# A change to a kernel

A Trainium2 kernel in Tile. Each change is traced through the code before it is run; then its result is given, and at the end why.

## The inputs

The reference program's inputs, by name, type and shape:

~~~text
x: float32 [2, 512, 256]
ctx_1024: float32 [2, 1024, 256]
mask_BxS2_if0: int32 [2, 1024]
g_xattn: float32 [4]
g_ffn: float32 [4]
L0_xattn_Wk: float32 [256, 256]
L0_xattn_bk: float32 [256]
L0_xattn_Wv: float32 [256, 256]
L0_xattn_bv: float32 [256]
L0_xattn_Wq: float32 [256, 256]
L0_xattn_bq: float32 [256]
L0_xattn_Woff: float32 [80, 256]
L0_xattn_boff: float32 [80]
L0_xattn_Wo: float32 [256, 256]
L0_xattn_bo: float32 [256]
L0_ffn_rhs: float32 [256, 256]
L1_xattn_Wq: float32 [16, 256, 8]
L1_xattn_Wk: float32 [16, 256, 8]
L1_xattn_Wv: float32 [16, 256, 8]
L1_xattn_Wo: float32 [128, 256]
L1_ffn_Wg: float32 [256, 8]
L1_ffn_bg: float32 [8]
L1_ffn_W1: float32 [8, 256, 1024]
L1_ffn_W2: float32 [8, 1024, 256]
L2_xattn_Wq: float32 [256, 256]
L2_xattn_bq: float32 [256]
L2_xattn_Wk: float32 [256, 256]
L2_xattn_bk: float32 [256]
L2_xattn_Wv: float32 [256, 256]
L2_xattn_bv: float32 [256]
L2_xattn_Wo: float32 [256, 256]
L2_xattn_bo: float32 [256]
L2_ffn_w1_w: float32 [1024, 256]
L2_ffn_w1_s: float32 [1024]
L2_ffn_w2_w: float32 [1024, 256]
L2_ffn_w2_s: float32 [1024]
L2_ffn_h1_w: float32 [1024, 1024]
L2_ffn_h1_s: float32 [1024]
L2_ffn_h2_w: float32 [1024, 1024]
L2_ffn_h2_s: float32 [1024]
L2_ffn_w3_w: float32 [256, 1024]
L2_ffn_w3_s: float32 [256]
L3_xattn_Wq: float32 [256, 32]
L3_xattn_bq: float32 [32]
L3_xattn_Wk: float32 [256, 32]
L3_xattn_bk: float32 [32]
L3_xattn_Wv: float32 [256, 32]
L3_xattn_bv: float32 [32]
L3_xattn_Wo: float32 [32, 256]
L3_xattn_bo: float32 [256]
L3_ffn_W_r: float32 [256, 256]
L3_ffn_W_k: float32 [256, 256]
L3_ffn_W_v: float32 [256, 256]
L3_ffn_mu_r: float32 [256]
L3_ffn_mu_k: float32 [256]
~~~

## The kernel

This version passes the check below. Parts that the changes do not touch are left out, as marked.

~~~python
from contextlib import ExitStack
import numpy as np
import concourse.bacc as bacc
import concourse.bass as bass
import concourse.tile as tile
from concourse import mybir
from concourse.bass import ts
from concourse.bass_utils import run_bass_kernel_spmd
from concourse.masks import make_identity
from concourse._compat import with_exitstack
F32 = mybir.dt.float32
I32 = mybir.dt.int32
BF16 = mybir.dt.bfloat16
AF = mybir.ActivationFunctionType
ALU = mybir.AluOpType
AX = mybir.AxisListType
P = 128
B, S, D = 2, 512, 256
M = 1024
T = B * S
NB = T // P
BPB = S // P
DC = D // P
NH0, NK, HD0 = 16, 5, 16
NSMP = NH0 * NK
# ... lines 26 to 31 stand in the diff
    "g": 8, "bq0": 256, "boff": 80, "bo0": 256, "bg": 8,
    "bv2": 512, "bo2": 256, "w3s": 256, "bv3": 256, "bo3": 256,
}
COLS = {
    "bk0": 2, "bv0": 2, "bq0": 2, "heads": 64, "bk1": 4, "bq2": 4, "bk2": 4, "w1s": 8, "w2s": 8, "h1s": 8, "h2s": 8,
    "bq3": 2, "bk3": 2, "mur": 2, "muk": 2,
}
def _offsets(sizes):
    at, out = 0, {}
    for name, n in sizes.items():
        out[name] = slice(at, at + n)
        at += n
    return out, at
ROW_AT, NROW = _offsets(ROWS)
COL_AT, NCOL = _offsets(COLS)
def ts_(i, n):
    return slice(i * n, (i + 1) * n)
def _bc(ap, shape):
    return ap.broadcast_to(shape)
class _Net:
    def __init__(self, ctx: ExitStack, tc: tile.TileContext, d, out):
        self.tc, self.nc, self.d, self.out = tc, tc.nc, d, out
        pool = lambda name, bufs, **k: ctx.enter_context(tc.tile_pool(name=name, bufs=bufs, **k))
        self.const = pool("const", 1)
        self.ctx = ctx
        self.hp = pool("hp", 1)
        self.wk = pool("wk", 2)
        self.sm = pool("sm", 3)
        self.pss = pool("pss", 2, space=bass.MemoryType.PSUM)
        self.ps1 = pool("ps1", 4, space=bass.MemoryType.PSUM)
        self.dram = pool("dram", 1, space=bass.MemoryType.DRAM)
        self.flip = 0
    def after_layer_0(self):
        self.big = self.ctx.enter_context(self.tc.tile_pool(name="big", bufs=1))
    def wide(self, name):
        return lambda shape: self.big.tile(shape, F32, tag="wide", name=name, bufs=4)
    def copy(self, out, in_):
        self.flip ^= 1
        if self.flip:
            self.nc.scalar.copy(out, in_)
        else:
            self.nc.vector.tensor_copy(out, in_)
    def row(self, name):
        return self.rows[:, ROW_AT[name]]
# ... lines 76 to 81 left out
    def setup(self):
        nc, d = self.nc, self.d
        self.x = self.const.tile([P, NB, D], F32, name="x")
        xv = d["x"].rearrange("(n p) f -> p n f", p=P)
        self.ctxT = self.const.tile([P, DC, B, M + 1], F32, name="ctxT")
        for dc in range(DC):
            nc.sync.dma_start(
                self.ctxT[:, dc, :, :M], d["ctxT"][ts(dc, P)].rearrange("p (b m) -> p b m", b=B)
            )
        self.rows = self.const.tile([P, NROW], F32, name="rows")
        nc.scalar.dma_start(self.rows, d["rows"].partition_broadcast(P))
        self.cols = self.const.tile([P, NCOL], F32, name="cols")
        nc.scalar.dma_start(self.cols, d["cols"])
        for b in range(B):
            nc.scalar.dma_start(self.x[:, ts(b, BPB)], xv[:, ts(b, BPB)])
        nc.vector.memset(self.ctxT[:, :, :, M : M + 1], 0.0)
        self.ident = self.const.tile([P, P], F32, name="ident")
        make_identity(nc, self.ident)
        self.identb = self.const.tile([P, P], BF16, name="identb")
        nc.vector.tensor_copy(self.identb, self.ident)
        self.ones = self.const.tile([P, P], F32, name="ones")
        nc.vector.memset(self.ones, 1.0)
        self.tg = self.const.tile([P, 8], F32, name="tg")
        nc.scalar.activation(self.tg, self.row("g"), AF.Tanh)
    def statistics(self):
        nc = self.nc
        st = self.sm.tile([P, NB, 6], F32, tag="st", name="st")
        mv = self.sm.tile([P, NB, 2], F32, tag="mv", name="mv")
        for n in range(NB):
            nc.vector.bn_stats(st[:, n, :], self.x[:, n, :])
            nc.vector.bn_aggr(mv[:, n, :], st[:, n, :])
        rs = self.sm.tile([P, NB], F32, tag="rs", name="rs")
        nc.vector.tensor_scalar(rs, mv[:, :, 1], LN_EPS, None, ALU.add)
        nc.scalar.activation(rs, rs, AF.Sqrt)
        nc.vector.reciprocal(rs, rs)
        return mv[:, :, 0], rs
    def normalized(self, n, stats):
        mean, rs = stats
        h = self.wk.tile([P, D], F32, tag="h", name="h", bufs=2)
        self.nc.vector.tensor_scalar(
            h, self.x[:, n, :], mean[:, n : n + 1], rs[:, n : n + 1], ALU.subtract, ALU.mult
        )
        return h
    def norm_transposed(self):
        stats = self.statistics()
        hT = self.hp.tile([P, DC, T], F32, tag="hT", name="hT")
        for n2 in range(NB // 2):
            tp = self.ps1.tile([P, DC, 2, P], F32, tag="one", name="tp")
            for k in range(2):
                h = self.normalized(2 * n2 + k, stats)
                for dc in range(DC):
                    self.nc.tensor.transpose(tp[:, dc, k, :], h[:, ts(dc, P)], self.ident)
            self.copy(hT[:, :, ts(n2, 2 * P)], tp.rearrange("p c k t -> p c (k t)"))
        return hT
    def residual(self, n, ps, gate, bias=None):
        nc = self.nc
        if bias is not None:
            t = self.wk.tile([P, D], F32, tag="res", name="res")
            nc.vector.tensor_tensor(t, ps, self.row(bias), ALU.add)
            ps = t
        nc.vector.scalar_tensor_tensor(
            self.x[:, n, :], ps, self.tg[:, gate : gate + 1], self.x[:, n, :], ALU.mult, ALU.add
        )
    def project_out(self, n, o, width, w, gate, bank, bias=None):
# ... lines 146 to 148 left out
        tp = bank(DC * P).rearrange("p (c t) -> p c t", c=DC)
        for c in range(ncc):
            nc.tensor.transpose(tp[:cp, c, :], o[:, c * cp : (c + 1) * cp], self.ident)
        oT = self.wk.tile([P, DC, P], F32, tag="oT", name="oT")
        self.copy(oT[:cp, :ncc, :], tp[:cp, :ncc, :])
        ps = bank(D)
# ... lines 155 to 159 left out
    def sampled_attention(self):
        nc, tc = self.nc, self.tc
        with ExitStack() as ctx:
            lp = ctx.enter_context(tc.tile_pool(name="l0", bufs=1))
# ... lines 164 to 168 left out
            hT = self.norm_transposed()
            with tc.tile_pool(name="l0w", bufs=1) as wp:
                self.window_attention(wp, hT, wq, m, bad)
            flag = nc.values_load(bad[0:1, 0:1], min_val=0, max_val=1)
# ... lines 173 to 175 left out
                ps = self.ps1.tile([P, D], F32, tag="one", name="pso0")
# ... lines 177 to 182 left out
    def window_attention(self, lp, hT, wq, m, bad):
        nc, tc = self.nc, self.tc
        W = 8
        wk = self.weight("wkT0", D, D, lp, "wk")
        wv = self.weight("wvT0", D, D, lp, "wv")
# ... lines 188 to 193 left out
        edge = self.ps1.tile([P, 2, DC, B, 7], F32, tag="one", name="edge")
        for i, (to, w, bias) in enumerate(((KW, wk, "bk0"), (VW, wv, "bv0"))):
            for c in range(DC):
                for b in range(B):
                    ps = self.ps1.tile([P, S], F32, tag="one", name="pkv")
# ... lines 199 to 221 left out
            ps = self.pss.tile([P, T], F32, tag="sc", name="pqT")
# ... lines 223 to 232 left out
        for b in range(B):
            ps = [self.ps1.tile([P, S], F32, tag="one", name=f"ps0{w4}") for w4 in range(2)]
            for c in range(DC):
                for w4 in range(2):
                    pr = [lp.tile([P, 2, S], F32, tag="pr", bufs=5, name="pr") for _ in range(2)]
# ... lines 238 to 250 left out
        with tc.tile_pool(name="loc", bufs=1) as tp:
# ... lines 252 to 254 left out
        by_token = [
            self.pss.tile([P, BPB, 2, 4, 32], F32, tag="sc", name="s0") for _ in range(B)
# ... lines 257 to 266 left out
        for b in range(B):
            self.window_weights(lp, b, by_token[b], hat, A)
            tp = self.ps1.tile([P, BPB, P], F32, tag="one", name="tpA")
# ... lines 270 to 274 left out
        for b in range(B):
            for c in range(DC):
                acc = self.ps1.tile([P, S], F32, tag="one", name="acc")
                for t in range(4):
                    odd, r0 = t // 2, 2 * (t % 2)
                    pw = self.pss.tile([P, 2, S], F32, tag="sc", name="pw0")
# ... lines 281 to 286 left out
                    pv = lp.tile([P, 2, S], F32, tag="pr", bufs=5, name="pv0")
# ... lines 288 to 299 left out
    def outside(self, lp, m, pos, bad):
        nc = self.nc
        NS = NB * NSMP
# ... lines 303 to 318 left out
        ps = self.ps1.tile([P, 1], F32, tag="one", name="pcnt")
        nc.tensor.matmul(ps, lhsT=self.ones, rhs=cnt, start=True, stop=True)
        nc.vector.tensor_scalar(bad, ps, float(P * NS), None, ALU.is_lt)
    def hats(self, lp, m, pos):
        nc = self.nc
        NS = NB * NSMP
# ... lines 325 to 327 left out
        nc.scalar.activation(hat, hat, AF.Relu, bias=self.ones[:, 0:1], scale=-1.0)
# ... lines 329 to 336 left out
    def window_weights(self, lp, b, s, hat, A):
        nc = self.nc
        N5 = BPB * NSMP
        sh = [P, BPB, NH0, NK]
        dims = lambda x: x.rearrange("p (n h k) -> p n h k", h=NH0, k=NK)
        new = lambda name, n: lp.tile([P, n], F32, tag=name, name=name, bufs=2)
        h = [dims(hat[:, j, b * N5 : (b + 1) * N5]) for j in range(4)]
        sc, t = new("sc0", N5), new("sc1", N5)
        sw = s.rearrange("p n a w h -> p n (a w) h")
        for j in range(4):
            to = sc if j == 0 else t
# ... lines 348 to 353 left out
        mx = new("mx0", N5 // NK)
        flat = [P, N5 // NK, NK]
        nc.vector.tensor_reduce(mx, by_head(sc), AX.X, ALU.max)
        nc.vector.tensor_tensor(by_head(sc), by_head(sc), _bc(mx.unsqueeze(2), flat), ALU.subtract)
        nc.scalar.activation(sc, sc, AF.Exp, scale=0.5 * HD0**-0.5)
# ... lines 359 to 369 left out
    def gathered_attention(self, hT, wq, m):
        nc, tc = self.nc, self.tc
        with ExitStack() as ctx:
            lp = ctx.enter_context(tc.tile_pool(name="l0g", bufs=1))
# ... lines 374 to 378 left out
            for b in range(B):
                for j in range(M // P):
                    ps = self.pss.tile([P, 2, 512], F32, tag="sc", name="pkv")
# ... lines 382 to 390 left out
                    kv = lp.tile([P, NH0, 2, 32], F32, tag="kv", bufs=2, name="kv")
# ... lines 392 to 404 left out
                ps = self.ps1.tile([P, D], F32, tag="one", name="pq")
# ... lines 406 to 412 left out
            HB = NH0 // 2
            HS = HB * NK
            for n in range(NB):
                o = lp.tile([P, D], F32, tag="o", name="o0", bufs=2)
                for hb in range(2):
                    g = lp.tile([P, HS, 64], F32, tag="g", name="g", bufs=2)
                    c0 = n * NSMP + hb * HS
                    for c in range(HS):
                        nc.gpsimd.indirect_dma_start(
                            out=g[:, c, :],
                            out_offset=None,
                            in_=table[:, :],
                            in_offset=bass.IndirectOffsetOnAxis(
# ... lines 426 to 432 left out
                tp = self.ps1.tile([P, DC, P], F32, tag="one", name="tpg")
# ... lines 434 to 436 left out
    def locations(self, lp, tp, qT, woff, m):
        nc, d = self.nc, self.d
        NS = NB * NSMP
# ... lines 440 to 445 left out
        pm = self.ps1.tile([P, B], F32, tag="one", name="pm")
# ... lines 447 to 455 left out
        nc.gpsimd.iota(
            ii, pattern=[[0, B], [P, BPB], [0, NH0], [1, NK]], base=-(NK + 1) // 2,
            channel_multiplier=1,
# ... lines 459 to 463 left out
            ps = self.ps1.tile([P, NSMP], F32, tag="one", name="poff")
# ... lines 465 to 489 left out
        for b in range(B):
            sl = ts(b, NS // B)
            q = tp.tile([P, NS // B], F32, tag="lq", bufs=2, name="q2")
# ... lines 493 to 496 left out
        nc.vector.tensor_scalar(m, m, float(M) / float(M - 1), -0.5, ALU.mult, ALU.add)
        return pos
    def neighbours(self, tp, m):
        nc = self.nc
        NS = NB * NSMP
        row = tp.tile([P, NS], F32, name="row")
        nc.vector.tensor_scalar(row, m, -0.5, MAGIC, ALU.add, ALU.add)
        nc.vector.tensor_scalar(row, row, MAGIC, 0.0, ALU.subtract, ALU.max)
        nc.vector.tensor_scalar(row, row, float(M - 2), None, ALU.min)
        nc.vector.tensor_tensor(m, m, row, ALU.subtract)
        wa = tp.tile([P, NS], F32, name="wa")
        wb = tp.tile([P, NS], F32, name="wb")
        for w, at in ((wa, 0.0), (wb, -1.0)):
# ... lines 510 to 513 left out
        bi = tp.tile([P, NS], I32, tag="lt", bufs=2, name="bi")
        nc.gpsimd.iota(
            bi, pattern=[[M * NH0, B], [0, BPB], [1, NH0], [0, NK]], base=0, channel_multiplier=0
        )
        bf = tp.tile([P, NS], F32, tag="lt", bufs=2, name="bf")
        nc.vector.tensor_copy(bf, bi)
        idx = tp.tile([P, NS], I32, name="idx")
        nc.vector.scalar_tensor_tensor(idx, row, float(NH0), bf, ALU.mult, ALU.add)
        return wa, wb, idx
    def sampled_block(self, l2, g, wa, wb, q, o, HB, HS):
        nc = self.nc
        kv = l2.tile([P, HS, 32], F32, tag="kvi", name="kvi")
        kw = l2.tile([P, HS, 32], F32, tag="kwi", name="kwi")
        sh = [P, HS, 32]
        nc.vector.tensor_tensor(kv, g[:, :, 0:32], _bc(wa.unsqueeze(2), sh), ALU.mult)
        nc.vector.tensor_tensor(kw, g[:, :, 32:64], _bc(wb.unsqueeze(2), sh), ALU.mult)
        nc.vector.tensor_tensor(kv, kv, kw, ALU.add)
        pr = l2.tile([P, HB, NK, HD0], F32, tag="pr", name="pr")
        nc.vector.tensor_tensor(
            pr,
            kv[:, :, 0:HD0].rearrange("p (h k) f -> p h k f", k=NK),
            _bc(q.rearrange("p (h f) -> p h f", f=HD0).unsqueeze(2), [P, HB, NK, HD0]),
            ALU.mult,
        )
        sc = self.sm.tile([P, HB, NK], F32, tag="sc0", name="sc0")
        nc.vector.tensor_reduce(sc, pr, AX.X, ALU.add)
        mx = self.sm.tile([P, HB], F32, tag="mx0", name="mx0")
        nc.vector.tensor_reduce(mx, sc, AX.X, ALU.max)
        nc.vector.tensor_tensor(sc, sc, _bc(mx.unsqueeze(2), [P, HB, NK]), ALU.subtract)
        nc.scalar.activation(sc, sc, AF.Exp, scale=HD0**-0.5)
        nc.vector.tensor_reduce(mx, sc, AX.X, ALU.add)
        nc.vector.reciprocal(mx, mx)
        nc.vector.tensor_tensor(sc, sc, _bc(mx.unsqueeze(2), [P, HB, NK]), ALU.mult)
        nc.vector.tensor_tensor(
            pr.rearrange("p h k f -> p (h k) f"),
            kv[:, :, HD0:32],
            _bc(sc.rearrange("p h k -> p (h k)").unsqueeze(2), [P, HS, HD0]),
            ALU.mult,
        )
        nc.vector.tensor_reduce(
            o.rearrange("p (h f) -> p h f", f=HD0),
            pr.rearrange("p h k f -> p h f k"),
            AX.X,
            ALU.add,
        )
    def int8_ffn(self, gate):
        nc = self.nc
        with ExitStack():
            lp = lambda shape, dt, name: self.big.tile(shape, dt, tag="e", name=name, bufs=4)
            rT = self.weight("rhsT", D, D, self.big, "q")
            am = self.sm.tile([P, DC], F32, tag="am", name="am")
            nc.vector.tensor_reduce(am, rT, AX.X, ALU.max, apply_absolute_value=True)
            nc.vector.tensor_scalar(am, am, 1e-12, None, ALU.max)
            ra = self.sm.tile([P, DC], F32, tag="ra", name="ra")
            nc.vector.tensor_scalar(ra, am, 1.0 / 127.0, None, ALU.mult)
            rr = self.sm.tile([P, DC], F32, tag="rr", name="rr")
# ... lines 570 to 573 left out
            tp = self.ps1.tile([P, DC, D], BF16, tag="one", name="tpr")
            for c in range(DC):
                for k in range(DC):
                    nc.tensor.transpose(tp[:, k, ts(c, P)], rq[:, c, ts(k, P)], self.identb)
            rw = lp([P, DC, D], BF16, "rw")
            nc.vector.tensor_copy(rw, tp)
            dg = lp([P, DC, P], F32, "dg")
            ps = self.ps1.tile([P, D], F32, tag="one", name="prs")
            for c in range(DC):
                nc.vector.tensor_scalar(dg[:, c, :], self.ident, ra[:, c : c + 1], None, ALU.mult)
                nc.tensor.matmul(
                    ps[:, ts(c, P)], lhsT=self.ones, rhs=dg[:, c, :], start=True, stop=True
                )
            rsb = lp([P, D], F32, "rsb")
            nc.vector.tensor_copy(rsb, ps)
            stats = self.statistics()
            for n in range(NB):
                h = self.normalized(n, stats)
                la = self.sm.tile([P, 1], F32, tag="la", name="la")
                nc.vector.tensor_reduce(la, h, AX.X, ALU.max, apply_absolute_value=True)
                nc.vector.tensor_scalar(la, la, 1e-12, 1.0 / 127.0, ALU.max, ALU.mult)
                lr = self.sm.tile([P, 1], F32, tag="lr", name="lr")
                nc.vector.reciprocal(lr, la)
                hq = self.wk.tile([P, D], BF16, tag="hq", name="hq")
                self.quantize(hq, h, lr)
# ... lines 599 to 605 stand in the diff
                    nc.tensor.matmul(
                        ps, lhsT=hqT[:, c, :], rhs=rw[:, c, :], start=(c == 0), stop=(c == DC - 1)
                    )
                t = self.wk.tile([P, D], F32, tag="res", name="ti8")
                nc.vector.scalar_tensor_tensor(
                    t, ps, la, rsb, ALU.mult, ALU.mult
                )
                self.residual(n, t, gate)
    def quantize(self, out, in_, inv):
        nc = self.nc
        t = self.wk.tile([P, D], F32, tag="qt", name="qt")
        nc.vector.tensor_scalar(t, in_, inv, MAGIC, ALU.mult, ALU.add)
        nc.vector.tensor_scalar(out, t, MAGIC, None, ALU.subtract)
    def keys_values(self, name, H, HD, bv=None):
        nc = self.nc
        G = H // 4
# ... lines 622 to 627 stand in the diff
                ps = self.pss.tile([P, M], F32, tag="sc", name="pk")
                for dc in range(DC):
                    for t in range(2):
                        nc.tensor.matmul(
                            ps[:, ts(t, 512)], lhsT=wk[:, dc, ts(c, P)],
                            rhs=self.ctxT[:, dc, b, ts(t, 512)],
                            start=(dc == 0), stop=(dc == DC - 1),
                        )
# ... lines 636 to 659 stand in the diff
        HV = H * HD
        G = H // 4
        rows = min(HV, P)
        nch = HV // rows
        wq = self.weight(f"{name}_wq", D, G * P, self.wk, "wproj")
        wo = self.wk.tile([P, DC, D], F32, tag="wo", name="wo", bufs=1)
        nc.sync.dma_start(
            wo[:rows, :nch, :], self.d[f"{name}_wo"].rearrange("(c p) n -> p c n", c=nch)
        )
        hT = self.norm_transposed()
        QT = self.big.tile([P, G, T], F32, tag="q", name="QT")
        for c in range(G):
            ps = self.pss.tile([P, T], F32, tag="sc", name="pQ")
            for dc in range(DC):
                for t in range(2):
                    nc.tensor.matmul(
                        ps[:, ts(t, 512)], lhsT=wq[:, dc, ts(c, P)], rhs=hT[:, dc, ts(t, 512)],
                        start=(dc == 0), stop=(dc == DC - 1),
                    )
            if bq is not None:
# ... lines 680 to 682 left out
            else:
                self.copy(QT[:, c, :], ps)
        nms = [
            self.sm.tile([P, BPB, 4, 32], F32, tag=f"nms{k}", name=f"nms{k}", bufs=1)
# ... lines 687 to 690 left out
        groups = [(b, g) for b in range(B) for g in range(G)]
        N = len(groups)
        NU = 4 * BPB
# ... lines 694 to 696 left out
        banks = [self.ps1.tile([P, S], F32, tag="one", name=f"bank{k}") for k in range(4)]
# ... lines 698 to 700 left out
        def largest(u):
# ... lines 702 to 704 left out
            if s == 0:
                part[n] = self.sm.tile([P, BPB, 2, 4], F32, tag="part", name="part", bufs=2)
            sc = self.pss.tile([P, 2, 512], F32, tag="sc", name="scores")
            for i in range(2):
                r = 32 * (2 * pair + i)
                nc.tensor.matmul(
                    sc[:, i, :], lhsT=QT[r : r + 32, g, (b * BPB + k) * P : (b * BPB + k + 1) * P],
                    rhs=KT[g][r : r + 32, b, ts(half, 512)], start=True, stop=True,
                )
            nc.vector.tensor_reduce(
                part[n][:, k, half, 2 * pair : 2 * pair + 2], sc, AX.X, ALU.max, negate=True
            )
        def augment(n):
            b, g = groups[n]
            nm = nms[n % 2]
            nc.vector.tensor_tensor(
                nm[:, :, :, HD], part[n][:, :, 0, :], part[n][:, :, 1, :], ALU.min
            )
            tp = bank(S)
            for k in range(BPB):
                nc.tensor.transpose(
                    tp[:, ts(k, P)], nm[:, k].rearrange("p h f -> p (h f)"), self.ident
                )
            qa = self.wk.tile([P, S], F32, tag="qa", name="qa")
            nc.vector.tensor_tensor(qa, tp, QT[:, g, ts(b, S)], ALU.add)
            augmented[n] = qa
# ... lines 731 to 739 left out
        def values(n, j, e):
            b, g = groups[n]
            po = bank(S)
            for h in range(4):
                nc.tensor.matmul(
                    po[32 * h : 32 * h + 32, :], lhsT=V[b][:, j, ts(4 * g + h, 32)],
                    rhs=e[:, h, :], start=True, stop=True,
                )
            if j == 0:
                part["oT"] = self.big.tile([P, S], F32, tag="avT", name="avT", bufs=2)
                nc.scalar.copy(part["oT"], po)
            else:
                t = self.big.tile([P, S], F32, tag="avj", name="avj", bufs=2)
                nc.scalar.copy(t, po)
                nc.gpsimd.tensor_tensor(part["oT"], part["oT"], t, ALU.add)
        def divided(n):
            b, g = groups[n]
            oT = part["oT"]
            if g == 0:
                out[b] = self.wk.tile([P, BPB, HV], F32, tag="o4", name="o4", bufs=1)
            tp = bank(BPB * P).rearrange("p (k h f) -> p k h f", k=BPB, h=4)
            for k in range(BPB):
                nc.tensor.transpose(
                    tp[:, k].rearrange("p h f -> p (h f)"), oT[:, ts(k, P)], self.ident
                )
            rc = self.sm.tile([P, BPB, 4], F32, tag="rc", name="rc", bufs=2)
            nc.vector.reciprocal(rc, tp[:, :, :, HD])
            nc.vector.tensor_tensor(
                out[b][:, :, 4 * HD * g : 4 * HD * (g + 1)].rearrange(
                    "p k (h f) -> p k h f", f=HD
                ),
                tp[:, :, :, :HD],
                _bc(rc.unsqueeze(3), [P, BPB, 4, HD]),
                ALU.mult,
            )
        def finished(b, k):
            self.project_out(b * BPB + k, out[b][:, k, :], HV, wo, gate, bank, bo)
# ... lines 777 to 783 left out
        def up_to(u):
            nonlocal ahead
            while ahead < min(u, N * NU):
                largest(ahead)
                ahead += 1
                if ahead % NU == 0:
                    later.append([2, augment, ahead // NU - 1])
                yield
        for _ in up_to(LEAD):
            run_later()
        for n in range(N):
            for s in range(NU):
                run_later()
                for _ in up_to(n * NU + s + 1 + LEAD):
                    pass
                j = s // 2
                if s % 2 == 0:
                    e = self.big.tile([P, 4, S], F32, tag="e", name="e", bufs=4)
                for h in (2, 3) if s % 2 == 0 else (0, 1):
                    exponentials(n, j, h, e)
                if s % 2 == 1:
                    later.append([LAG, values, n, j, e])
                    if s == NU - 1:
                        later.append([LAG + 2, divided, n])
                        b, g = groups[n]
                        if g == G - 1:
                            for k in range(BPB):
# ... lines 811 to 817 stand in the diff
            w1 = self.wide("w1e")([P, DC, HID])
            nc.sync.dma_start(w1, d["W1"][e].rearrange("(c p) n -> p c n", p=P))
            w2 = self.wide("w2e")([P, HC, D])
# ... lines 821 to 827 stand in the diff
                nc.tensor.matmul(
                    ps[:, n, :], lhsT=hT[:, dc, ts(n, P)], rhs=wg[:, dc, :],
# ... lines 830 to 836 stand in the diff
        nc.vector.tensor_tensor(p, p, _bc(r.unsqueeze(2), sh), ALU.subtract)
        nc.scalar.activation(p, p, AF.Exp)
# ... lines 839 to 891 stand in the diff
        w2 = self.weight("w2T", D, HID, self.big, "wide", bufs=4)
        hT = self.norm_transposed()
        def pairs(name):
            t = [
                self.big.tile([P, 2, T], F32, tag="e", name=f"{name}{k}", bufs=4)
                for k in range(HC // 2)
            ]
            return lambda c, at: t[c // 2][:, c % 2, at]
        def halves(name):
            t = [self.big.tile([P, HC, 512], F32, tag=f"v{k}", name=f"{name}{k}") for k in range(2)]
            return lambda c, at: t[at.start // 512][:, c, at.start % 512 : at.start % 512 + at.stop - at.start]
        h1 = pairs("hid1")
        for oc in range(HC):
            pa = self.pss.tile([P, T], F32, tag="sc", name="pa")
            pb = self.pss.tile([P, T], F32, tag="sc", name="pb")
            for ps, w in ((pa, w1), (pb, w2)):
                for dc in range(DC):
                    for t in range(2):
                        nc.tensor.matmul(
                            ps[:, ts(t, 512)], lhsT=w[:, dc, ts(oc, P)], rhs=hT[:, dc, ts(t, 512)],
                            start=(dc == 0), stop=(dc == DC - 1),
                        )
            si = self.wk.tile([P, T], F32, tag="e", name="si")
            nc.scalar.activation(si, pa, AF.Silu, scale=self.col("w1s")[:, oc : oc + 1])
            for t in range(2):
                nc.vector.scalar_tensor_tensor(
                    h1(oc, ts_(t, 512)), pb[:, ts(t, 512)], self.col("w2s")[:, oc : oc + 1],
# ... lines 919 to 921 left out
        self.gelu_layer("h1T", "h1s", h1, h2)
        h3 = pairs("hid3")
        self.gelu_layer("h2T", "h2s", h2, h3)
        w3 = self.weight("w3T", HID, D, self.big, "wide", bufs=4)
        for n in range(NB):
            ps = self.ps1.tile([P, D], F32, tag="one", name="pw3")
            for c in range(HC):
                nc.tensor.matmul(
                    ps, lhsT=h3(c, ts_(n, P)), rhs=w3[:, c, :], start=(c == 0), stop=(c == HC - 1)
                )
            t = self.wk.tile([P, D], F32, tag="res", name="tw3")
            nc.vector.tensor_tensor(t, ps, self.row("w3s"), ALU.mult)
            self.residual(n, t, gate)
    def gelu_layer(self, name, scale, src, dst):
        nc = self.nc
        OW = 2 * P
        for og in range(HID // OW):
            w = self.wide("wg_h")([P, HC, OW])
# ... lines 940 to 942 left out
            for k in range(2):
                oc = 2 * og + k
                ps = self.pss.tile([P, T], F32, tag="sc", name="pg")
                for c in range(HC):
                    for t in range(2):
                        nc.tensor.matmul(
                            ps[:, ts(t, 512)], lhsT=w[:, c, ts(k, P)], rhs=src(c, ts_(t, 512)),
                            start=(c == 0), stop=(c == HC - 1),
# ... lines 951 to 956 left out
    def channel_mix_ffn(self, gate, done):
        nc = self.nc
        wr = self.weight("wrT", D, D, self.big, "wide", bufs=4)
        wkk = self.weight("wkT", D, D, self.big, "wide", bufs=4)
        wv = self.weight("wvT", D, D, self.big, "wide", bufs=4)
        om = self.sm.tile([P, 2 * DC], F32, tag="om", name="om", bufs=1)
        nc.vector.tensor_scalar(om[:, :DC], self.col("mur"), -1.0, 1.0, ALU.mult, ALU.add)
        nc.vector.tensor_scalar(om[:, DC:], self.col("muk"), -1.0, 1.0, ALU.mult, ALU.add)
        hT = self.norm_transposed()
        mixed = []
        for i, (mu, tag) in enumerate((("mur", "v0"), ("muk", "v1"))):
            m = self.big.tile([P, DC, B, S], F32, tag=tag, name=f"mix_{mu}")
            for dc in range(DC):
                h = hT[:, dc, :].rearrange("p (b s) -> p b s", b=B)
# ... lines 971 to 978 left out
            mixed.append(m.rearrange("p c b s -> p c (b s)"))
        xr, xk = mixed
        kT = self.big.tile([P, DC, T], F32, tag="q", name="kact")
        for ec in range(DC):
            ps = self.pss.tile([P, T], F32, tag="sc", name="pkm")
# ... lines 984 to 988 left out
                    )
            rl = self.wk.tile([P, T], F32, tag="e", name="rl")
            nc.scalar.activation(rl, ps, AF.Relu)
            nc.vector.tensor_tensor(kT[:, ec, :], rl, rl, ALU.mult)
        for n in range(NB):
            pr = self.ps1.tile([P, D], F32, tag="one", name="pr3")
            pv = self.ps1.tile([P, D], F32, tag="one", name="pv3")
            for ps, a, w in ((pr, xr, wr), (pv, kT, wv)):
                for dc in range(DC):
                    nc.tensor.matmul(
                        ps, lhsT=a[:, dc, ts(n, P)], rhs=w[:, dc, :],
                        start=(dc == 0), stop=(dc == DC - 1),
                    )
            sg = self.wk.tile([P, D], F32, tag="res", name="sg")
            nc.scalar.activation(sg, pr, AF.Sigmoid)
            nc.vector.tensor_tensor(sg, sg, pv, ALU.mult)
            self.residual(n, sg, gate)
            done(n)
# ... lines 1007 to 1019 stand in the diff
        scale = float(np.float32(1.0) / np.sqrt(np.float32(32.0)))
        self.attention("l3", *kv, 8, 4, scale, 3, "bq3", "bo3")
        self.channel_mix_ffn(
            7, lambda n: self.nc.sync.dma_start(ov[:, n, :], self.x[:, n, :])
        )
@with_exitstack
def flamingo_kernel(ctx: ExitStack, tc: tile.TileContext, d, out):
    _Net(ctx, tc, d, out).run()
def _by_32(w, heads, behind=0.0):
    hd = w.shape[-1] // heads
    out = np.zeros((*w.shape[:-1], heads, 32), w.dtype)
    out[..., :hd] = w.reshape(*w.shape[:-1], heads, hd)
    out[..., hd] = behind
    return out.reshape(*w.shape[:-1], heads * 32)
def _layout(i):
    i = {k: np.asarray(v) for k, v in i.items()}
    by_head = lambda w: w.transpose(1, 0, 2).reshape(D, -1)
    pair = lambda k, v: np.stack(
        [k.reshape(*k.shape[:-1], 16, 16), v.reshape(*v.shape[:-1], 16, 16)], axis=-2
    ).reshape(*k.shape[:-1], 512)
    d = {
        "x": i["x"].reshape(T, D),
        "ctxT": i["ctx_1024"].transpose(2, 0, 1).reshape(D, B * M),
        "mask": i["mask_BxS2_if0"],
        "wkvT0": pair(i["L0_xattn_Wk"].T, i["L0_xattn_Wv"].T),
        "wkT0": i["L0_xattn_Wk"].T,
        "wvT0": i["L0_xattn_Wv"].T,
        "wqT0": i["L0_xattn_Wq"].T,
        "woffT0": i["L0_xattn_Woff"].T,
        "woT0": i["L0_xattn_Wo"].T,
        "rhsT": i["L0_ffn_rhs"].T,
# ... lines 1051 to 1054 left out
        "wg": i["L1_ffn_Wg"],
        "W1": i["L1_ffn_W1"],
        "W2": i["L1_ffn_W2"],
        "w1T": i["L2_ffn_w1_w"].T,
        "w2T": i["L2_ffn_w2_w"].T,
        "h1T": i["L2_ffn_h1_w"].T,
        "h2T": i["L2_ffn_h2_w"].T,
        "w3T": i["L2_ffn_w3_w"].T,
        "wrT": i["L3_ffn_W_r"].T,
        "wkT": i["L3_ffn_W_k"].T,
        "wvT": i["L3_ffn_W_v"].T,
    }
    for name, heads in (("l2", 16), ("l3", 8)):
# ... lines 1068 to 1072 left out
    rows = {
# ... lines 1074 to 1076 left out
        "bv2": _by_32(i["L2_xattn_bv"], 16, 1.0), "bo2": i["L2_xattn_bo"],
        "w3s": i["L2_ffn_w3_s"], "bv3": _by_32(i["L3_xattn_bv"], 8, 1.0), "bo3": i["L3_xattn_bo"],
    }
    d["rows"] = np.concatenate([rows[k] for k in ROWS])
# ... lines 1081 to 1089 left out
    cols = {k: v.reshape(-1, P).T for k, v in cols.items()}
    p = np.arange(P)
    head = 8 * np.arange(DC)[:, None] + p // HD0
    cols["heads"] = (head.T[:, :, None] == np.arange(32)).astype(np.float32).reshape(P, -1)
    own = (p % NH0)[:, None, None, None] == head[None, None]
    odd = (p // NH0 % 2)[:, None, None, None] == np.arange(2)[None, :, None, None]
    d["spread"] = (own & odd).astype(np.float32).reshape(P, -1)
    d["bkv"] = pair(i["L0_xattn_bk"], i["L0_xattn_bv"])
    d["cols"] = np.concatenate([cols[k] for k in COLS], axis=1)
    return {k: np.ascontiguousarray(v) for k, v in d.items()}
def kernel(**inputs):
# ... lines 1101 to 1103 left out
    d = {
        k: nc.dram_tensor(
            f"in_{k}", v.shape, mybir.dt.from_np(v.dtype), kind="ExternalInput"
# ... lines 1107 to 1109 left out
    out = nc.dram_tensor("out", (T, D), F32, kind="ExternalOutput").ap()
# ... lines 1111 to 1113 left out
    return r.results[0]["out"].reshape(B, S, D)
~~~

## The check

Each version is built for the chip and then run in the instruction-level simulator with its race detector on. The run must end, and the outputs must be finite and agree with the reference within bounds. A version can fail by a data race, a semaphore race, a deadlock, NaN or inf, wrong values, a read of memory that it has not written, or a refusal by the build. The simulator fills memory that was never written with NaN and refuses most reads of bytes that still belong to an earlier tile. Tile gives a tile its slot at its first write; tiles of one tag take their slots in the order in which the code first writes them, while other ready work may be reordered; a deadlock over slots is found when the kernel is built. The race detector takes semaphore waits and drains, with what follows from them, as order. Queue order serves between TensorE's matmuls and transposes, except in the row-tile case below; on another engine it does not order a compute instruction's write after an earlier compute instruction's read, whatever the distance. It also counts as data races, when nothing orders them, two engines on one PSUM bank and 32-partition quadrant, reads included; two matmuls from different row tiles of one tiling mode into one bank and quadrant; and two Pool instructions in which different Q7 cores both read or both write the same 16 partitions, the cores being counted from each operand's start partition. A wait on an engine's compute instruction covers its earlier compute instructions. Most reads of SBUF or PSUM bytes last written under another tensor's name are refused, padding included.

## Change 1, to the kernel above

~~~diff
--- before.py
+++ after.py
@@ -26,6 +26,8 @@
 HID = 1024
 HC = HID // P
 NE = 8
+CAP = 192
+HCAP = CAP // 2
 LN_EPS = 1e-5
 MAGIC = 12582912.0
 ROWS = {
@@ -599,7 +601,7 @@
                 tp = self.ps1.tile([P, DC, P], BF16, tag="one", name="tpq")
                 for c in range(DC):
                     nc.tensor.transpose(tp[:, c, :], hq[:, ts(c, P)], self.identb)
-                hqT = self.wk.tile([P, DC, P], BF16, tag="hqT", name="hqT")
+                hqT = self.wk.tile([P, DC, P], BF16, tag="oT", name="hqT")
                 self.copy(hqT, tp)
                 ps = self.ps1.tile([P, D], F32, tag="one", name="pi8")
                 for c in range(DC):
@@ -622,6 +624,24 @@
         bk = self.col(f"bk{name[1]}")
         wk = self.weight(f"{name}_wk", D, G * P, self.wk, "wproj")
         wv = self.weight(f"{name}_wv", D, H * 32, self.wk, "wproj")
+        V = []
+        for b in range(B):
+            v = self.big.tile([P, M // P, H * 32], F32, tag=f"v{b}", name=f"V{b}")
+            V.append(v)
+            for j in range(M // P):
+                ps = self.ps1.tile([P, H * 32], F32, tag="one", name="pv")
+                for dc in range(DC):
+                    nc.tensor.matmul(
+                        ps, lhsT=self.ctxT[:, dc, b, ts(j, P)], rhs=wv[:, dc, :],
+                        start=(dc == 0), stop=(dc == DC - 1),
+                    )
+                if bv is not None:
+                    nc.vector.tensor_tensor(v[:, j, :], ps, self.row(bv), ALU.add)
+                else:
+                    self.copy(v[:, j, :], ps)
+            if bv is None:
+                ones = v.rearrange("p j (h f) -> p j h f", f=32)[:, :, :, HD]
+                nc.gpsimd.memset(ones, 1.0)
         KT = [self.wide("KT")([P, B, M]) for _ in range(G)]
         for c in range(G):
             for b in range(B):
@@ -636,24 +656,6 @@
                 nc.scalar.activation(
                     KT[c][:, b, :], ps, AF.Identity, bias=bk[:, c : c + 1]
                 )
-        V = []
-        for b in range(B):
-            v = self.big.tile([P, M // P, H * 32], F32, tag=f"v{b}", name=f"V{b}")
-            V.append(v)
-            for j in range(M // P):
-                ps = self.ps1.tile([P, H * 32], F32, tag="one", name="pv")
-                for dc in range(DC):
-                    nc.tensor.matmul(
-                        ps, lhsT=self.ctxT[:, dc, b, ts(j, P)], rhs=wv[:, dc, :],
-                        start=(dc == 0), stop=(dc == DC - 1),
-                    )
-                if bv is not None:
-                    nc.vector.tensor_tensor(v[:, j, :], ps, self.row(bv), ALU.add)
-                else:
-                    self.copy(v[:, j, :], ps)
-            if bv is None:
-                ones = v.rearrange("p j (h f) -> p j h f", f=32)[:, :, :, HD]
-                nc.gpsimd.memset(ones, 1.0)
         return KT, V
     def attention(self, name, KT, V, H, HD, scale, gate, bq=None, bo=None):
         nc = self.nc
@@ -811,7 +813,7 @@
                                 later.append([LAG + 5 + 2 * k, finished, b, k])
         while later:
             run_later()
-    def moe_ffn(self, gate):
+    def moe_ffn(self, gate, meanwhile):
         nc, d = self.nc, self.d
         wg = self.weight("wg", D, NE, self.sm, "wg", bufs=1)
         def load(e):
@@ -821,7 +823,99 @@
             nc.sync.dma_start(w2, d["W2"][e].rearrange("(c p) n -> p c n", p=P))
             return w1, w2
         ws = load(0)
-        hT = self.norm_transposed()
+        stats = self.statistics()
+        rows = self.big.tile([P, NB, D], F32, tag="q", name="rows_h")
+        hT = self.hp.tile([P, DC, T], F32, tag="hT", name="hT")
+        for n2 in range(NB // 2):
+            tp = self.ps1.tile([P, DC, 2, P], F32, tag="one", name="tp")
+            for k in range(2):
+                n = 2 * n2 + k
+                nc.vector.tensor_scalar(
+                    rows[:, n, :], self.x[:, n, :], stats[0][:, n : n + 1], stats[1][:, n : n + 1],
+                    ALU.subtract, ALU.mult,
+                )
+                for dc in range(DC):
+                    nc.tensor.transpose(tp[:, dc, k, :], rows[:, n, ts(dc, P)], self.ident)
+            self.copy(hT[:, :, ts(n2, 2 * P)], tp.rearrange("p c k t -> p c (k t)"))
+        p, dest, some, many = self.gates(gate, hT, wg)
+        for n in range(NB):
+            nc.gpsimd.indirect_dma_start(
+                out=self.xg[:, :],
+                out_offset=bass.IndirectOffsetOnAxis(ap=dest[:, n : n + 1], axis=0),
+                in_=rows[:, n, :],
+                in_offset=None,
+            )
+        def arrive(e):
+            xe = self.big.tile([HCAP, 2, D], F32, tag="avT", name="xe", bufs=2)
+            nc.scalar.dma_start(
+                xe, self.xg[e * CAP : (e + 1) * CAP].rearrange("(t p) f -> p t f", p=HCAP)
+            )
+            tp = self.ps1.tile([P, DC, 2, HCAP], F32, tag="one", name="tpx")
+            for t in range(2):
+                for dc in range(DC):
+                    nc.tensor.transpose(
+                        tp[:, dc, t, :], xe[:, t, ts(dc, P)], self.ident[:HCAP, :HCAP]
+                    )
+            xeT = self.wk.tile([P, DC, CAP], F32, tag="qa", name="xeT")
+            self.copy(xeT, tp.rearrange("p c t s -> p c (t s)"))
+            return xeT
+        def hidden(xeT, w1):
+            h1 = self.big.tile([P, HC, CAP], F32, tag="e", name="h1", bufs=4)
+            for fp in range(HC // 4):
+                ps = self.pss.tile([P, 2, 2, 256], F32, tag="sc", name="ph1")
+                for k in range(4):
+                    for dc in range(DC):
+                        nc.tensor.matmul(
+                            ps[:, k // 2, k % 2, :CAP], lhsT=w1[:, dc, ts(4 * fp + k, P)],
+                            rhs=xeT[:, dc, :], start=(dc == 0), stop=(dc == DC - 1),
+                        )
+                for k2 in range(2):
+                    to, fr = h1[:, 4 * fp + 2 * k2 : 4 * fp + 2 * k2 + 2, :], ps[:, k2, :, :CAP]
+                    if k2:
+                        nc.vector.tensor_scalar(to, fr, 0.0, None, ALU.max)
+                    else:
+                        nc.scalar.activation(to, fr, AF.Relu)
+            return h1
+        def leave(e, h1, w2):
+            y = self.big.tile([HCAP, 2, D], F32, tag="avj", name="ye", bufs=2)
+            ps = self.ps1.tile([HCAP, 2, D], F32, tag="one", name="py")
+            for t in range(2):
+                for fc in range(HC):
+                    nc.tensor.matmul(
+                        ps[:, t, :], lhsT=h1[:, fc, ts(t, HCAP)], rhs=w2[:, fc, :],
+                        start=(fc == 0), stop=(fc == HC - 1),
+                    )
+            self.copy(y, ps)
+            nc.scalar.dma_start(
+                self.yg[e * CAP : (e + 1) * CAP].rearrange("(t p) f -> p t f", p=HCAP), y
+            )
+        before = None
+        for e in range(NE):
+            xeT = arrive(e)
+            h1 = hidden(xeT, ws[0])
+            if before is not None:
+                leave(*before)
+            before = (e, h1, ws[1])
+            if e + 1 < NE:
+                ws = load(e + 1)
+        leave(*before)
+        meanwhile()
+        for n in range(NB):
+            y = self.wk.tile([P, D], F32, tag="res", name="yn")
+            nc.gpsimd.indirect_dma_start(
+                out=y,
+                out_offset=None,
+                in_=self.yg[:, :],
+                in_offset=bass.IndirectOffsetOnAxis(ap=dest[:, n : n + 1], axis=0),
+            )
+            nc.vector.scalar_tensor_tensor(
+                self.x[:, n, :], y, some[:, n : n + 1], self.x[:, n, :], ALU.mult, ALU.add
+            )
+        flag = nc.values_load(many[0:1, 0:1], min_val=0, max_val=1)
+        with self.tc.If(flag != 0):
+            self.all_experts(hT, p)
+    def gates(self, gate, hT, wg):
+        nc = self.nc
         ps = self.ps1.tile([P, NB, NE], F32, tag="one", name="plg")
         for n in range(NB):
             for dc in range(DC):
@@ -830,7 +924,7 @@
                     start=(dc == 0), stop=(dc == DC - 1),
                 )
         sh = [P, NB, NE]
-        new = lambda k, shape: self.sm.tile(shape, F32, tag=f"gt{k}", name=f"gt{k}", bufs=1)
+        new = lambda k, shape, dt=F32: self.sm.tile(shape, dt, tag=f"gt{k}", name=f"gt{k}", bufs=1)
         p, r, q = new(0, sh), new(1, [P, NB]), new(2, sh)
         nc.vector.tensor_tensor(p, ps, _bc(self.row("bg").unsqueeze(1), sh), ALU.add)
         nc.vector.tensor_reduce(r, p, AX.X, ALU.max)
@@ -839,53 +933,105 @@
         nc.vector.tensor_reduce(r, p, AX.X, ALU.add)
         nc.vector.reciprocal(r, r)
         nc.vector.tensor_tensor(p, p, _bc(r.unsqueeze(2), sh), ALU.mult)
-        ri, rk = self.sm.tile([P, NE], I32, tag="ri", name="ri", bufs=1), new(3, [P, NE])
-        nc.gpsimd.iota(ri, pattern=[[-1, NE]], base=NE, channel_multiplier=0)
-        nc.vector.tensor_copy(rk, ri)
+        rk = self.rank
         nc.vector.tensor_reduce(r, p, AX.X, ALU.max)
         nc.vector.tensor_tensor(q, p, _bc(r.unsqueeze(2), sh), ALU.is_equal)
         nc.vector.tensor_tensor(q, q, _bc(rk.unsqueeze(1), sh), ALU.mult)
         nc.vector.tensor_reduce(r, q, AX.X, ALU.max)
         nc.vector.tensor_tensor(q, q, _bc(r.unsqueeze(2), sh), ALU.is_equal)
         nc.vector.tensor_tensor(p, p, q, ALU.mult)
-        pd = self.ps1.tile([P, NB, NE], F32, tag="one", name="pd")
-        nc.tensor.matmul(
-            pd.rearrange("p n e -> p (n e)"), lhsT=self.ones, rhs=p.rearrange("p n e -> p (n e)"),
-            start=True, stop=True,
-        )
-        dn = new(4, [P, NE])
-        nc.vector.tensor_reduce(dn, pd.rearrange("p n e -> p e n"), AX.X, ALU.add)
+        qc = new(5, [P, NB + 1, NE])
+        nc.gpsimd.memset(qc[:, 0, :], 0.0)
+        for n in range(NB):
+            nc.vector.tensor_tensor(qc[:, n + 1, :], qc[:, n, :], q[:, n, :], ALU.add)
+        flat = lambda t: t.rearrange("p n e -> p (n e)")
+        pr = self.ps1.tile([P, NB, NE], F32, tag="one", name="prk")
+        nc.tensor.matmul(flat(pr), lhsT=self.upper, rhs=flat(q), start=True, stop=False)
+        nc.tensor.matmul(flat(pr), lhsT=self.ones, rhs=flat(qc[:, :NB, :]), start=False, stop=True)
+        pd = self.ps1.tile([P, NB + 1, NE], F32, tag="one", name="pd")
+        nc.tensor.matmul(flat(pd[:, :NB, :]), lhsT=self.ones, rhs=flat(p), start=True, stop=True)
+        nc.tensor.matmul(pd[:, NB, :], lhsT=self.ones, rhs=qc[:, NB, :], start=True, stop=True)
+        t, own, home = new(6, sh), new(7, [P, NB]), new(8, [P, NB])
+        nc.vector.tensor_tensor(t, q, pr, ALU.mult)
+        nc.vector.tensor_reduce(own, t, AX.X, ALU.add)
+        nc.vector.tensor_tensor(t, q, _bc(self.first.unsqueeze(1), sh), ALU.mult)
+        nc.vector.tensor_reduce(home, t, AX.X, ALU.add)
+        nc.vector.tensor_tensor(home, home, own, ALU.add)
+        nc.vector.tensor_scalar(own, own, float(CAP), None, ALU.is_ge)
+        t2, dest = new(9, [P, NB]), new(10, [P, NB], I32)
+        nc.vector.tensor_tensor(t2, self.behind, home, ALU.subtract)
+        nc.vector.tensor_tensor(t2, t2, own, ALU.mult)
+        nc.vector.tensor_tensor(dest, home, t2, ALU.add)
+        dn, some, mx = new(4, [P, NE]), new(11, [P, NB]), new(12, [P, 1])
+        few, many = new(13, [P, 1]), new(14, [P, 1], I32)
+        nc.vector.tensor_reduce(mx, pd[:, NB, :], AX.X, ALU.max)
+        nc.vector.tensor_scalar(few, mx, float(CAP), None, ALU.is_le)
+        nc.vector.tensor_scalar(many, mx, float(CAP), None, ALU.is_gt)
+        nc.vector.tensor_reduce(dn, pd[:, :NB, :].rearrange("p n e -> p e n"), AX.X, ALU.add)
         nc.vector.tensor_scalar(dn, dn, 1e-6, None, ALU.add)
         nc.vector.reciprocal(dn, dn)
         nc.vector.tensor_tensor(p, p, _bc(dn.unsqueeze(1), sh), ALU.mult)
         nc.vector.tensor_scalar(p, p, float(T), self.tg[:, gate : gate + 1], ALU.mult, ALU.mult)
+        nc.vector.tensor_reduce(some, p, AX.X, ALU.add)
+        nc.vector.tensor_scalar(some, some, few, None, ALU.mult)
+        return p, dest, some, many
+    def prepare_routing(self):
+        nc = self.nc
+        self.xg = self.dram.tile([NE * CAP + T, D], F32, name="xg")
+        self.yg = self.dram.tile([NE * CAP + T, D], F32, name="yg")
+        zero = self.wk.tile([P, D], F32, tag="h", name="zero", bufs=2)
+        nc.gpsimd.memset(zero, 0.0)
+        for to, k in ((self.xg[: NE * CAP], NE * CAP // P), (self.yg[NE * CAP :], T // P)):
+            nc.scalar.dma_start(
+                to.rearrange("(k p) f -> p k f", p=P), _bc(zero.unsqueeze(1), [P, k, D])
+            )
+        self.rank, self.first, self.behind = (
+            self.const.tile([P, n], F32, name=name)
+            for n, name in ((NE, "rank"), (NE, "first"), (NB, "behind"))
+        )
+        for to, n, step, base, by in (
+            (self.rank, NE, -1, NE, 0), (self.first, NE, CAP, 0, 0), (self.behind, NB, P, NE * CAP, 1)
+        ):
+            i = self.sm.tile([P, 8], I32, tag="ri", name="ri", bufs=1)
+            nc.gpsimd.iota(i, pattern=[[step, n]], base=base, channel_multiplier=by)
+            nc.vector.tensor_copy(to, i)
+        self.upper = self.const.tile([P, P], F32, name="upper")
+        nc.gpsimd.memset(self.upper, 1.0)
+        nc.gpsimd.affine_select(
+            out=self.upper, in_=self.upper, pattern=[[1, P]], compare_op=ALU.is_gt, fill=0.0,
+            base=0, channel_multiplier=-1,
+        )
+    def all_experts(self, hT, p):
+        nc, d = self.nc, self.d
         for e in range(NE):
-            w1, w2 = ws
-            if e + 1 < NE:
-                ws = load(e + 1)
-            h1 = [
-                self.big.tile([P, HC, 512], F32, tag=tag, name=f"h1{tag}") for tag in ("v0", "v1")
-            ]
-            for fc in range(HC):
-                ps = self.pss.tile([P, T], F32, tag="sc", name="ph1")
-                for dc in range(DC):
-                    for t in range(2):
+            w1 = self.big.tile([P, DC, HID], F32, tag="e", name="w1a", bufs=4)
+            nc.sync.dma_start(w1, d["W1"][e].rearrange("(c p) n -> p c n", p=P))
+            w2 = self.big.tile([P, HC, D], F32, tag="e", name="w2a", bufs=4)
+            nc.sync.dma_start(w2, d["W2"][e].rearrange("(c p) n -> p c n", p=P))
+            for t in range(2):
+                h1 = [
+                    self.big.tile([P, HC // 2, 512], F32, tag="e", name=f"h1{k}", bufs=4)
+                    for k in range(2)
+                ]
+                for fc in range(HC):
+                    ps = self.ps1.tile([P, 512], F32, tag="one", name="ph1")
+                    for dc in range(DC):
                         nc.tensor.matmul(
-                            ps[:, ts(t, 512)], lhsT=w1[:, dc, ts(fc, P)], rhs=hT[:, dc, ts(t, 512)],
+                            ps, lhsT=w1[:, dc, ts(fc, P)], rhs=hT[:, dc, ts(t, 512)],
                             start=(dc == 0), stop=(dc == DC - 1),
                         )
-                nc.scalar.activation(h1[0][:, fc, :], ps[:, 0:512], AF.Relu)
-                nc.vector.tensor_scalar(h1[1][:, fc, :], ps[:, 512:1024], 0.0, None, ALU.max)
-            for n in range(NB):
-                ps = self.ps1.tile([P, D], F32, tag="one", name="py")
-                for fc in range(HC):
-                    nc.tensor.matmul(
-                        ps, lhsT=h1[n // BPB][:, fc, ts(n % BPB, P)], rhs=w2[:, fc, :],
-                        start=(fc == 0), stop=(fc == HC - 1),
-                    )
-                nc.vector.scalar_tensor_tensor(
-                    self.x[:, n, :], ps, p[:, n, e : e + 1], self.x[:, n, :], ALU.mult, ALU.add
-                )
+                    nc.scalar.activation(h1[fc // 4][:, fc % 4, :], ps, AF.Relu)
+                for n in range(t * BPB, (t + 1) * BPB):
+                    ps = self.ps1.tile([P, D], F32, tag="one", name="py")
+                    for fc in range(HC):
+                        nc.tensor.matmul(
+                            ps, lhsT=h1[fc // 4][:, fc % 4, ts(n % BPB, P)], rhs=w2[:, fc, :],
+                            start=(fc == 0), stop=(fc == HC - 1),
+                        )
+                    nc.vector.scalar_tensor_tensor(
+                        self.x[:, n, :], ps, p[:, n, e : e + 1], self.x[:, n, :],
+                        ALU.mult, ALU.add,
+                    )
     def ternary_ffn(self, gate):
         nc = self.nc
         w1 = self.weight("w1T", D, HID, self.big, "wide", bufs=4)
@@ -1007,13 +1153,14 @@
     def run(self):
         ov = self.out.rearrange("(n p) f -> p n f", p=P)
         self.setup()
+        self.prepare_routing()
         self.sampled_attention()
         self.after_layer_0()
         kv = self.keys_values("l1", 16, 8)
         self.int8_ffn(4)
         self.attention("l1", *kv, 16, 8, D**-0.5, 1)
-        self.moe_ffn(5)
-        kv = self.keys_values("l2", 16, 16, "bv2")
+        kv = []
+        self.moe_ffn(5, lambda: kv.extend(self.keys_values("l2", 16, 16, "bv2")))
         self.attention("l2", *kv, 16, 16, 0.25, 2, "bq2", "bo2")
         self.ternary_ffn(6)
         kv = self.keys_values("l3", 8, 4, "bv3")
~~~

### Trace

**Step 1. Hunks in order.**
- Constants `CAP = 192`, `HCAP = 96`.
- `int8_ffn`: `hqT` moves to `wk` tag `oT`.
- `keys_values`: the V block (tags `v0`, `v1`, PSUM `one`) moves ahead of KT (tag `wide`).
- `moe_ffn`: rows are scattered to DRAM `xg`, run per expert in 192-slot batches, written to `yg` and gathered. Tags are `q`, `hT`, `one`, `avT`, `qa`, `e`, `sc`, `avj`, `res`, and `keys_values` l2 runs inside.
- `gates`: ranks, destinations, `some`, `many`; tags `gt5` to `gt14` are new and `gt3` goes.
- `prepare_routing`: DRAM tiles, zero fills, `rank`, `first`, `behind`, `upper`.
- `all_experts`: the old dense path under `If`, on tag `e`.
- `run`: a call to `prepare_routing`, and `kv` filled by a callback.

**Step 2. `hqT` in tag `oT`.** `oT` is [P, 2, 128] F32, 1024 B; `hqT` in BF16 is 512 B. Both are in `wk`, so the slot is large enough, and each `hqT` dies after its two matmuls.

**Step 3. V before KT.** V reads only `ctxT`, `wv` and the bias row; KT reads `ctxT` and `wk`. `wk` and `wv` are both still requested first. For l1, `nc.gpsimd.memset(ones, 1.0)` still follows the copies into the same tile. Neither block reads the other's result.

**Step 4. Are all DRAM bytes written before they are read?** `xg` and `yg` have 1536 + 1024 = 2560 rows. The first fill covers `xg[:1536]` with k = 12; the second covers `yg[1536:]` with k = 8. `arrive(7)` reads rows 1344 to 1535, inside the zeroed part. `leave` writes `yg` rows 0 to 1535 over e = 0..7, so the gather of `yg[:, :]` meets only written rows. `xg` above 1536 is never read. The zero source is a step-0 broadcast, and the Trainium skill allows a repeated source in a DMA. Both DRAM buffers are pool tiles, so zero fill, scatter, `arrive`, `leave` and gather are tracked accesses and receive waits.

**Step 5. Routing arithmetic.** `affine_select` keeps 1 where i − p > 0, so `upper` as `lhsT` gives token i the number of p < i: an exclusive rank. `qc[:, 0]` is zero and `qc[:, n+1] = qc[:, n] + q[:, n]`; the second matmul adds the earlier blocks. For n = 0 it adds 0; for n = 7, blocks 0 to 6. `q` is one-hot because `rank` is 8 − e, all distinct. `first` is 192·e; `behind` is 1536 + 128n + p, at most 2559. An `own` of 192 or more gives `behind`, else 192e + rank. Every destination is unique and below 2560, which also meets the skill's rule about repeated scatter indices. All are small exact integers in fp32, written to I32.

**Step 6. PSUM in `gates`.** Does the second `start=True` into `pd` destroy the first result? The first group is one complete matmul on columns 0..63; the second writes 64..71. The skill says `first_mm` clears bits and not data, and nothing accumulates later, so both survive. `prk` has its own bank for its start/stop pair. `t = q * pr` has one PSUM input.

**Step 7. Expert batch.** `xe` is [96, 2, 256], 2048 B, equal to `avT`. A transpose of [96, 128] uses `ident[:96, :96]` and writes all 128 partitions by 96 columns; `tpx` is 2·2·96·4 = 1536 B, one bank. Slot t·96 + s matches `"(t p) f -> p t f"`. `xeT` takes 1536 B of 2048. In `hidden`, `ps` is 4096 B; k = 0, 1 lie in bank 0 and k = 2, 3 in bank 1, each k closing before the next starts. ACT evacuates bank 0 and DVE bank 1, hence no bank is shared. `h1` is 8·192·4 = 6144 B in an 8192 B slot. In `leave`, `py` is 2048 B, M = 96; t = 0 closes before t = 1, and only 96 partitions are read.

**Step 8. Slots of `wide`.** At e = 0: w1(0), w2(0), then load(1) fills four. At e = 1, `leave(0)` precedes load(2), whose slots come from w1(0) and w2(0), both finished by instructions already traced. At e = 7 nothing is loaded. KT of l2 takes four slots after `leave(7)`. No later instruction is needed to free an earlier request. `rows` in `q` (8192 B of 16384) is last read by the scatters; the l2 `QT` comes afterwards. `v0` and `v1` are untouched by the experts.

**Step 9. Fallback.** If some expert exceeds 192, `few` = 0, so `some` = 0 and the gathered term adds a finite value times 0. `all_experts` then takes w1, w2 and two `h1` of 8192 B each from the four slots of `e`; at t = 1 the `h1` pair waits only for t = 0's matmuls. `hT` and `p` are still live, since `all_experts` reads them, and `keys_values` requests neither tag. With no overflow `few` = 1 and the branch is skipped. No token is counted twice.

**Step 10. SBUF space.** Visible `big`: wide 32768 + e 32768 + v0/v1 32768 + q 16384 + avT 4096 + avj 4096 = 122880. `const`: 8192 + 16416 + 8576 + 512 + 512 + 256 + 512 + 32 + 96 + 512 = 35616. `hp` 8192. `wk`: h 2048, res 2048, oT 2048, hq 1024, qt 2048, wproj 8192, wo 2048, qa 4096, e 8192, o4 4096 = 35840, taking `qa` at two slots. `sm` is about 7904. Sum 210432 against about 208 KiB, leaving about 2,400. Growth is 608 in `const` plus 768 in `sm`, less 1024 for `hqT`: +352. Tags in left-out lines and the layer-0 pools cannot be summed, so some risk of a refusal stays.

**Step 11. Pool work and callback.** `iota` fills [P, 8] with n = 8 each time; tag `ri` with one buffer makes the next `iota` follow the copy. All operands of the Pool `memset`, `iota` and `affine_select` start at partition 0 and lie in SBUF. `affine_select` on `upper` reads what the same cores wrote. `kv.extend` receives (KT, V) before `*kv` is used.

**Step 12. Weighing.** No fault was found. The riskiest new access is the scatter into `xg` followed by the `arrive` reads; it closes on `xg` being a tracked DRAM tile and on `dest` being unique and in range. Residual doubts are the tight SBUF total and tile requests under `If`. The forecast is that the version passes.

Verdict before the run: it passes the check (chance of passing: 80 in 100).

### Result

The version passed the check. It also gave the right result on a Trainium2 chip.

## Why change 1 passed

A near version deadlocked:

~~~text
DeadlockException: Deadlock detected!
Tile nms0_9991 (needed by I-9993, InstMemset from kernel.py::692) is waiting for a slot of tag 'nms0' (without tag= or offset=, a tile's tag is its name) of pool 'sm' (bufs=1); all of that tag's slots are held by nms0_7478.
Tile nms1_9992 (needed by I-9994, InstMemset from kernel.py::692) is waiting for a slot of tag 'nms1' (without tag= or offset=, a tile's tag is its name) of pool 'sm' (bufs=1); all of that tag's slots are held by nms1_7479.
[cut]
~~~

From that version to this one:

~~~diff
--- before.py
+++ after.py
@@ -1005,7 +1005,7 @@
         nc, d = self.nc, self.d
         for e in range(NE):
-            w1 = self.wide("w1a")([P, DC, HID])
+            w1 = self.big.tile([P, DC, HID], F32, tag="e", name="w1a", bufs=4)
             nc.sync.dma_start(w1, d["W1"][e].rearrange("(c p) n -> p c n", p=P))
-            w2 = self.wide("w2a")([P, HC, D])
+            w2 = self.big.tile([P, HC, D], F32, tag="e", name="w2a", bufs=4)
             nc.sync.dma_start(w2, d["W2"][e].rearrange("(c p) n -> p c n", p=P))
             for t in range(2):
~~~

The risky place is the fallback's weights. `meanwhile()` runs `keys_values("l2", ...)` before the `If`, and `KT = [self.wide("KT")([P, B, M]) for _ in range(G)]` with G = 4 takes all four `wide` slots. Those tiles are read by the `l2` attention, which the code writes after `moe_ffn`. A `wide` request inside `all_experts` would therefore need a slot that only later code frees, and that code comes behind the `If`.

This version writes `w1 = self.big.tile([P, DC, HID], F32, tag="e", name="w1a", bufs=4)`, and `w2` likewise. In tag `e` the routed `h1` tiles are finished and `keys_values` asks for none, so w1, w2 and the two `h1` fill exactly four slots. The second half's pair waits only for the first half's matmuls.

The near version differs only in using `self.wide` for both. Its printed message names `nms0` and `nms1`, held from another attention call, not `wide`. These are likely downstream waits of the same stall; the line naming `w1a` is likely in the cut part. The rule comes from the code together with Tile's slot order: one tag's tiles are first written in code order, whether or not the branch is taken at run time.

The trace in hindsight. The forecast was right. Step 9 carries the decision: it counts `w1, w2 and two h1 of 8192 B each from the four slots of e`. Step 8 notes that `KT of l2 takes four slots`, but the two are not joined, so the trace never says why `wide` would fail in the fallback. Step 10's sum recounts to 210432 B for the visible tags; it rested on left-out lines, and the build accepting the kernel settles it. The doubt in step 12 about `tile requests under If` is settled for the build. Whether the test's inputs take the overflow branch is not printed.

To carry over. When work that fills every slot of a tag is moved ahead of a conditional block and its tiles are read only after that block, check that no tile inside the block asks for the same tag, even if the branch is rarely taken.
